# A change to a kernel

A Trainium2 kernel in Tile for eight cores. Each change is traced through the code before it is run; then its result is given, and at the end why.

## The inputs

From the reference program:

~~~python
kernel_name = 'mk_seq_preln_d1_jaxref_r8_167e5a'
~~~

The reference program's inputs, by name, type and shape, before any split over the cores:

~~~text
L0_attn_x: bfloat16 [2, 1024, 128]
L0_attn_Wq: bfloat16 [128, 128]
L0_attn_bq: bfloat16 [128]
L0_attn_Wk: bfloat16 [128, 128]
L0_attn_bk: bfloat16 [128]
L0_attn_Wv: bfloat16 [128, 128]
L0_attn_bv: bfloat16 [128]
L0_attn_Wo: bfloat16 [128, 128]
L0_attn_bo: bfloat16 [128]
L0_attn_rel_emb: bfloat16 [32, 16]
L0_ffn_router_w: bfloat16 [8, 128]
L0_ffn_router_b: bfloat16 [8]
L0_ffn_w1: bfloat16 [8, 128, 512]
L0_ffn_b1: bfloat16 [8, 512]
L0_ffn_w2: bfloat16 [8, 512, 128]
L0_ffn_b2: bfloat16 [8, 128]
L0_ffn_gamma: bfloat16 [128]
L0_ffn_beta: bfloat16 [128]
~~~

## The kernel

This version passes the check below.

~~~python
import math
import numpy as np
import ml_dtypes
from contextlib import ExitStack
from concourse import mybir
import concourse.bass as bass
from concourse.libnrt import PhysicalAddress, get_dma_mask_from_physical, logical_to_physical_core_id
F32 = mybir.dt.float32
BF = mybir.dt.bfloat16
ACT = mybir.ActivationFunctionType
ALU = mybir.AluOpType
AX = mybir.AxisListType
P = 128
NH = 16
SCALE = 8 ** -0.5
HEADROOM = 24.0
EARLY = ((4, 30.0), (16, 14.0))
SLOPE = 1.5
EPS = 1e-5
LFLOOR = 1e-30
MASKED = -1e30
ALL_GOOD = 0x45800000
def input_shard_spec():
    return {"L0_attn_x": ("core_a", None, None)}
def _bucket(n):
    n = np.maximum(n, 0)
    large = 16 + (
        np.log(np.maximum(n, 1).astype(np.float32) / np.float32(16)) / math.log(128 / 16) * 16
    ).astype(np.int32)
    return np.where(n < 16, n, np.minimum(large, 31))
def _bf_consts():
    ident = np.eye(P)
    rev = np.eye(P)[::-1]
    blk = np.zeros((P, P))
    for r in range(P):
        if r % 16 < 8:
            blk[r, 16 * (r // 16) + 8] = -SLOPE
    return np.concatenate([ident, rev, blk], 1).astype(ml_dtypes.bfloat16)
def _center():
    return (np.eye(P) - 1.0 / P).astype(ml_dtypes.bfloat16)
def _onehot():
    onehot = np.zeros((32, 256))
    for u in range(0, 256):
        onehot[_bucket(np.array(255 - u)), u] += 1.0
        onehot[31, u] -= 1.0
    return onehot.astype(ml_dtypes.bfloat16)
def _shift_rows():
    t = np.ones((8, 2, P))
    t[:, 1] = 0.0
    for r in (0, 4):
        for rows, extra in reversed(EARLY):
            t[r, 1, P - rows:] = extra / HEADROOM
    return t.reshape(16, P).astype(ml_dtypes.bfloat16)
def _sel_table():
    p = np.arange(P)
    t = np.zeros((8, P, 18), np.float32)
    for r in range(8):
        j = r % 4
        for v in (1, 2, 3):
            t[r, :, 2 * (v - 1)] = j >= v
            t[r, :, 2 * (v - 1) + 1] = j < v
            t[r, :, 12 + 2 * (v - 1)] = 0.0 if j >= v else MASKED
            t[r, :, 13 + 2 * (v - 1)] = 0.0 if j < v else MASKED
    t[:, :, 8] = (p % 16 == 8) | (p % 16 == 9)
    t[:, :, 11] = 1.0 - t[:, :, 8]
    t[:, :, 9] = p % 32 < 16
    t[:, :, 10] = p % 32 >= 16
    return t.reshape(8 * P, 18)
def kernel(tc, ins, outs):
    nc = tc.nc
    x = ins["L0_attn_x"]
    out = outs[0]
    bfc_d = nc.inline_tensor(_bf_consts(), name="bfc")
    oh_d = nc.inline_tensor(_onehot(), name="ohc")
    cc_d = nc.inline_tensor(_center(), name="ccc")
    hx_d = nc.inline_tensor(_shift_rows(), name="hxc")
    sel_d = nc.inline_tensor(_sel_table(), name="selc")
    with tc.sbuf_pool(name="sb", bufs=1) as sb, tc.sbuf_pool(name="wk", bufs=4) as wk, \
            tc.psum_pool(name="ps", bufs=1) as ps, \
            tc.tile_pool(name="dr", bufs=1, space=bass.MemoryType.DRAM) as dr, tc.manual_schedule():
        def stile(dt=F32):
            return ps.tile([P, 1024 if dt == F32 else 2048], dt, name="S" if dt == F32 else "Sb", tag="S", bufs=3)
        def mtile(dt=F32):
            return ps.tile([P, 512 if dt == F32 else 1024], dt, name="m" if dt == F32 else "mb", tag="m")
        T = nc.tensor.transpose
        vec, act, pool = nc.vector, nc.scalar, nc.gpsimd
        def mm(o, l, r, start=False):
            nc.tensor.matmul(o, lhsT=l, rhs=r, start=start, stop=True, skip_group_check=True)
        xt = [sb.tile([P, 4, P], BF, name="xt%d" % h) for h in range(2)]
        xv = x[0].rearrange("(t p) d -> p t d", p=P)
        def xload(e, h, k):
            e.dma_start(out=xt[h][:, 2 * k:2 * k + 2, :], in_=xv[:, 4 * h + 2 * k:4 * h + 2 * k + 2, :])
        bfc = sb.tile([P, 384], BF, name="bfc_s")
        onehot = sb.tile([32, 256], BF, name="onehot")
        hx = sb.tile([2, P], BF, name="hx")
        wqk = sb.tile([P, 4, P], BF, name="wqk")
        bqrow = sb.tile([2, NH, 16], BF, name="bqrow")
        vec.memset(bqrow[:], 0.0)
        vec.memset(bqrow[:, :, 8:9], HEADROOM)
        emb = sb.tile([32, NH], BF, name="emb")
        act.preload_act_table_set("natural_log_exp_and_others")
        xload(nc.sync, 1, 0)
        xload(act, 1, 1)
        xload(nc.sync, 0, 0)
        xload(act, 0, 1)
        nc.sync.dma_start(out=bfc[:], in_=bfc_d[:, :])
        act.dma_start(out=wqk[:, 0, :], in_=ins["L0_attn_Wk"][:, :])
        nc.sync.dma_start(out=wqk[:, 1, :], in_=ins["L0_attn_Wq"][:, :])
        pool.dma_start(out=emb[:], in_=ins["L0_attn_rel_emb"][:, :])
        nc.sync.dma_start(out=bqrow[0:1, :, 0:8], in_=ins["L0_attn_bq"].rearrange("(o h d) -> o h d", o=1, d=8))
        act.dma_start(out=onehot[:], in_=oh_d[:, :])
        PE, SP, POOL = mybir.EngineType.PE, mybir.EngineType.SP, mybir.EngineType.Pool
        wz = sb.tile([P, P], BF, name="wz")
        vec.memset(wz[:], 0.0)
        zero = sb.tile([P, 256], BF, name="zero")
        vec.memset(zero[:], 0.0)
        k0 = stile()
        xps = stile(BF)
        S0 = stile()
        def busy(t, n):
            for _ in range(n):
                mm(t, wz[:], zero[:], start=True)
        busy(S0[:, 0:256], 16)
        pid = nc.partition_id(engines=[PE, SP, POOL])
        j = nc.snap(pid % 4, engines=[PE, SP, POOL])
        names = ["B0", "B4", "A0", "V2", "V3", "V1", "B1", "B3", "B2"]
        slot = {n: i for i, n in enumerate(names)}
        kbq = {"B4": 3 - j, "B3": 4 - j, "B2": 5 - j, "B1": 6 - j, "B0": 7 - j, "V2": 1 - ((j + 4) // 6),
               "V3": (j + 1) // 4, "V1": (j + 2) % 3, "A0": j}
        kof = {n: nc.snap(kbq[n] * P, engines=[PE]) for n in names}
        mq = mtile()
        mm(mq[:, 510:512], wz[:], wz[:, 0:2], start=True)
        sel = sb.tile([P, 18], F32, name="sel")
        nc.sync.dma_start(out=sel[:], in_=sel_d[bass.ds(pid * P, P), :])
        nc.sync.dma_start(out=hx[:], in_=hx_d[bass.ds(pid * 2, 2), :])
        nc.sync.dma_start(out=wqk[:, 2, :], in_=ins["L0_attn_Wv"][:, :])
        ident = bfc[:, 0:128]
        rev = bfc[:, 128:256]
        blk = bfc[:, 256:384]
        epsb = sb.tile([P, 2], F32, name="epsb")
        vec.memset(epsb[:, 0:1], EPS)
        vec.memset(epsb[:, 1:2], 1e-20)
        wT = sb.tile([P, 2, 2, 8, 16], BF, name="wT")
        vec.memset(wT[:], 0.0)
        ones = sb.tile([P, 256], BF, name="ones")
        vec.memset(ones[:], 1.0)
        er_d = dr.tile([NH, 640], BF, name="er_d")
        nc.sync.dma_start(out=er_d[:, 384:640], in_=ones[0:NH, :])
        V = sb.tile([P, 9, NH, 9], BF, name="V")
        pool.memset(V[:, :, :, 8:9], 1.0)
        er = sb.tile([NH, 384], BF, name="er")
        pool.memset(er[:, 256:384], 0.0)
        lr = sb.tile([NH, 384], F32, name="lr")
        pool.memset(lr[:, 256:384], MASKED)
        fl = sb.tile([P, 2, NH, 9], BF, name="fl")
        pool.memset(fl[:], 0.0)
        pool.memset(fl[:, :, :, 8:9], LFLOOR / P)
        W = xps[:, 1536:1792]
        erps = xps[0:NH, 1024:1536].bitcast(F32)
        wsq = sb.tile([P, 2, 8, 16], BF, name="wsq")
        pool.memset(wsq[:], 0.0)
        embp = sb.tile([32, NH], BF, name="embp")
        LB = sb.tile([P, 2, P], BF, name="LB")
        wn = sb.tile([P, 2], F32, name="wn")
        xna = sb.tile([P, 8, P], BF, name="xna")
        xnf = xna[:].rearrange("p t d -> p (t d)")
        st = [sb.tile([P, 4, 6], F32, name="st%d" % h) for h in range(2)]
        mv = [sb.tile([P, 4, 2], F32, name="mv%d" % h) for h in range(2)]
        lv = [sb.tile([P, 4], F32, name="lv%d" % h) for h in range(2)]
        rs = [sb.tile([P, 4], F32, name="rs%d" % h) for h in range(2)]
        def stats(h, ts):
            for t in ts:
                vec.bn_stats(out=st[h][:, t, :], in_=xt[h][:, t, :])
        def aggr(h):
            for t in range(4):
                vec.bn_aggr(out=mv[h][:, t, :], in_=st[h][:, t, :])
        def rstd(h):
            act.activation(lv[h][:], mv[h][:, :, 1], ACT.Ln, bias=epsb[:, 0:1])
            act.activation(rs[h][:], lv[h][:], ACT.Exp, scale=-0.5)
        def apply_(e, h, t):
            e.tensor_scalar(out=xna[:, 4 * h + t, :], in0=xt[h][:, t, :], scalar1=mv[h][:, t, 0:1],
                            scalar2=rs[h][:, t:t + 1], op0=ALU.subtract, op1=ALU.mult)
        eps_ = ps.tile([P, 512], F32, name="eps_", tag="O")
        QB = [mq[:, 0:P], eps_[:, 0:P]]
        k0v = k0[:, 0:256].rearrange("p (c n) -> p c n", c=2)
        tB0 = k0[:, 512:640].bitcast(BF)
        K = sb.tile([P, 2, 9 * P], BF, name="K")
        xT = sb.tile([P, 10 * P], BF, name="xT")
        wvT = sb.tile([P, P], BF, name="wvT")
        xTq0 = sb.tile([P, P], BF, name="xTq0")
        QM = sb.tile([P, 2, 2, 2, P], BF, name="QM")
        absB0 = sb.tile([P, P], mybir.dt.int32, name="absB0")
        absB1 = sb.tile([P, P], BF, name="absB1")
        absBv = [absB0[:].bitcast(BF).rearrange("p (q w) -> p q w", w=2)[:, :, 1], absB1[:]]
        absA = sb.tile([P, 2, P], mybir.dt.int32, name="absA")
        absAv = absA[:].rearrange("p c q -> p (c q)").bitcast(BF).rearrange("p (c q w) -> p c q w", c=2, w=2)
        def qproj(dst, xq):
            for c in range(2):
                mm(dst[c], wT[:, 1, c].rearrange("p h d -> p (h d)"), xq)
        def qshift(dst, ab):
            for c in range(2):
                mm(dst[c], LB[:, c, :], ab[c])
        bqf = bqrow[:].rearrange("o h d -> o (h d)")
        stats(1, range(4))
        aggr(1)
        stats(0, range(3))
        rstd(1)
        apply_(pool, 1, 3)
        for t in range(3):
            apply_(vec, 1, t)
        T(W[:, 0:P], wqk[:, 0, :], ident)
        for dst, fn in ((wT[:, 0, :, :, 0:8], ACT.Copy), (wsq[:, :, :, 0:8], ACT.Square)):
            act.activation(dst, W[:, 0:P].rearrange("p (c h d) -> p c h d", c=2, d=8), fn)
        stats(0, range(3, 4))
        aggr(0)
        pool.tensor_copy(out=embp[:].rearrange("b (g c l) -> b g c l", g=4, c=2),
                         in_=emb[:].rearrange("b (c g l) -> b g c l", c=2, g=4))
        for c in range(2):
            mm(eps_[:, 384 + c:385 + c], wsq[:, c].rearrange("p h d -> p (h d)"), ones[:, 0:1], start=(c == 0))
        act.activation(wn[:], eps_[:, 384:386], ACT.Ln, bias=epsb[:, 1:2])
        T(W[:, P:2 * P], wqk[:, 1, :], ident)
        act.activation(wT[:, 1, :, :, 0:8], W[:, P:2 * P].rearrange("p (c h d) -> p c h d", c=2, d=8), ACT.Copy)
        act.activation(wn[:], wn[:], ACT.Exp, scale=0.5)
        mm(QB[0], bqf[0:1, 0:P], ones[0:1, 0:P])
        T(tB0[:, 0:P], xnf[:, bass.ds(kof["B0"], P)], rev)
        T(tB0[:, P:2 * P], xnf[:, bass.ds(kof["B0"], P)], ident)
        mm(QB[1], bqf[0:1, P:2 * P], ones[0:1, 0:P])
        busy(S0[:, 0:256], 3)
        vec.tensor_copy(out=xT[:, 0:2 * P], in_=tB0)
        for c in range(2):
            vec.tensor_scalar(out=LB[:, c, :], in0=blk, scalar1=wn[:, c:c + 1], scalar2=None, op0=ALU.mult)
        qproj(QB, xT[:, 0:P])
        rstd(0)
        def tslot(n):
            i = slot[n]
            T(xps[:, (i - 1) * P:i * P], xnf[:, bass.ds(kof[n], P)], ident)
        def kproj(ps_, s0, s1, start=True):
            for c in range(2):
                mm(ps_[:, c], wT[:, 0, c].rearrange("p h d -> p (h d)"), xT[:, (s0 + 1) * P:(s1 + 1) * P], start=start)
        def kevac(dst0, dst1, src):
            vec.tensor_scalar(out=K[:, :, dst0 * P:dst1 * P], in0=src, scalar1=sel[:, 8:9], scalar2=None, op0=ALU.add)
        kproj(k0v, 0, 1)
        mm(erps, embp[:], onehot[:], start=True)
        busy(S0[:, 0:256], 2)
        apply_(pool, 0, 3)
        apply_(vec, 0, 0)
        vec.tensor_single_scalar(out=absB0[:], in_=QB[0].bitcast(mybir.dt.int32), scalar=0x7FFFFFFF,
                                 op=ALU.bitwise_and)
        act.activation(absB1[:], QB[1], ACT.Abs)
        act.activation(er[:, 0:256], erps, ACT.Exp, scale=SCALE)
        qshift(QB, absBv)
        busy(S0[:, 0:256], 3)
        apply_(vec, 0, 1)
        apply_(vec, 0, 2)
        act.activation(K[:, :, 0:P], k0v, ACT.Identity, bias=sel[:, 8:9])
        lmask = sel[:, 9:11]
        vec.tensor_tensor(out=QM[:, 1, :, 0, :], in0=QB[0].unsqueeze(1).to_broadcast([P, 2, P]),
                          in1=lmask.unsqueeze(2).to_broadcast([P, 2, P]), op=ALU.mult)
        for l in range(2):
            act.activation(QM[:, 1, l, 1], QB[1], ACT.Copy, scale=sel[:, 9 + l:10 + l])
        for n in names[1:3]:
            tslot(n)
        T(xps[:, 2 * P:3 * P], xnf[:, bass.ds(kof["A0"], P)], rev)
        vec.tensor_copy(out=xT[:, 2 * P:4 * P], in_=xps[:, 0:2 * P])
        vec.tensor_copy(out=xTq0[:], in_=xps[:, 2 * P:3 * P])
        act.activation(lr[:, 0:256], erps, ACT.Copy, scale=SCALE)
        Ss, Ps = {}, {}
        def qslot(n, g, c):
            if n[0] == "B":
                return QM[32 * g:32 * g + 32, 1, :, c, :]
            if n[0] == "V":
                return QV[32 * g:32 * g + 32, int(n[1]) - 1, :, c, :]
            return QM[32 * g:32 * g + 32, 0, :, c, :]
        def S_(i):
            n = names[i]
            Ss[i, 0], Ss[i, 1] = S0 if i == 0 and not Ss else stile(), stile()
            busy(Ss[i, 0][:, 0:256], 2 if i else 0)
            for c in range(2):
                for g in range(4):
                    mm(Ss[i, g // 2][:, (g % 2) * 512 + c * 256:(g % 2) * 512 + (c + 1) * 256],
                       K[32 * g:32 * g + 32, c, i * P:(i + 1) * P], qslot(n, g, c), start=(c == 0))
        def exp_(i, hp):
            Pt = wk.tile([P, 8, P], BF, name="Pt", bufs=12)
            act.activation(Pt[:].rearrange("p h q -> p (h q)"), Ss[i, hp][:], ACT.Exp)
            Ps[i, hp] = Pt
        def mul_(i, hp):
            n = names[i]
            if n == "V1":
                e = EV[:, hp * 8:hp * 8 + 8, :]
            elif n == "B1":
                e = E[:, hp * 8:hp * 8 + 8, 0:128]
            else:
                e = E[:, hp * 8:hp * 8 + 8, 128:256]
            Pm = wk.tile([P, 8, P], BF, name="Pm")
            vec.tensor_tensor(out=Pm[:], in0=Ps[i, hp][:], in1=e, op=ALU.mult)
            Ps[i, hp] = Pm
        def vchunk(s0, s1):
            vb = mtile()
            vproj(vb, s0, s1)
            vevac(vb, s0, s1)
        def PV(i, hp):
            n = names[i]
            for k in range(8):
                gi, c, l = k // 4, (k // 2) % 2, k % 2
                h = c * 8 + (hp * 2 + gi) * 2 + l
                if n[0] == "V":
                    o_ap, rhs = O[:, :, h, :], VV[:, int(n[1]) - 1, h, :, :]
                else:
                    o_ap, rhs = O[:, 0 if n[0] == "A" else 1, h, :], V[:, i, h, :]
                mm(o_ap, Ps[i, hp][:, k, :], rhs)
        def kpair_mm(s0, kp):
            kpv = kp[:].rearrange("p (c n) -> p c n", c=2)
            kproj(kpv, s0, s0 + 2)
            return kpv
        def kpair(s0):
            kevac(s0, s0 + 2, kpair_mm(s0, mtile()))
        def otile(dt=F32):
            return ps.tile([P, 512 if dt == F32 else 1024], dt, name="o" if dt == F32 else "ob", tag="O")
        S_(0)
        exp_(0, 0)
        qa = otile()
        QAp = qa[:, 0:256].rearrange("p (c q) -> p c q", c=2)
        QA = [QAp[:, 0], QAp[:, 1]]
        kp1 = mtile()
        K1 = kp1[:, 0:256].rearrange("p (c n) -> p c n", c=2)
        K2 = kp1[:, 256:512].rearrange("p (c n) -> p c n", c=2)
        kproj(K1, 1, 2)
        kevac(1, 2, K1)
        for c in range(2):
            mm(QA[c], bqf[0:2, c * P:(c + 1) * P], hx[:], start=(c == 0))
        qproj(QA, xTq0[:])
        vec.tensor_single_scalar(out=absA[:], in_=QAp.bitcast(mybir.dt.int32), scalar=0x7FFFFFFF, op=ALU.bitwise_and)
        kproj(K2, 2, 3)
        exp_(0, 1)
        S_(1)
        kevac(2, 3, K2)
        qshift(QA, [absAv[:, 0, :, 1], absAv[:, 1, :, 1]])
        vec.tensor_tensor(out=QM[:, 0], in0=QAp.unsqueeze(1).to_broadcast([P, 2, 2, P]),
                          in1=lmask.unsqueeze(2).unsqueeze(3).to_broadcast([P, 2, 2, P]), op=ALU.mult)
        xp2 = mtile(BF)
        for i in range(3, 9):
            T(xp2[:, (i - 3) * P:(i - 2) * P], xnf[:, bass.ds(kof[names[i]], P)], ident)
        T(xp2[:, 6 * P:7 * P], wqk[:, 2, :], ident)
        vec.tensor_copy(out=xT[:, 4 * P:7 * P], in_=xp2[:, 0:3 * P])
        vec.tensor_copy(out=wvT[:], in_=xp2[:, 6 * P:7 * P])
        vec.tensor_copy(out=xT[:, 7 * P:10 * P], in_=xp2[:, 3 * P:6 * P])
        exp_(1, 0)
        S_(2)
        kp3 = kpair_mm(3, otile())
        kevac(3, 4, kp3[:, :, 0:P])
        kevac(4, 5, kp3[:, :, P:2 * P])
        exp_(1, 1)
        nc.sync.dma_start(out=er_d[:, 0:384], in_=er[:])
        E = sb.tile([P, NH, 256], BF, name="E")
        EV = sb.tile([P, NH, P], BF, name="EV")
        er_ap = er_d[:, :]
        far = nc.snap(384 - ((j + 3) // 4) * 384, engines=[SP])
        for q4 in range(4):
            nc.sync.dma_start(
                out=E[:, q4 * 4:q4 * 4 + 4, :],
                in_=bass.AP(tensor=er_ap.tensor, offset=er_ap.offset + q4 * 4 * 640,
                            ap=[[1, P], [640, 4], [1, 256]]))
        nc.sync.dma_start(out=EV[:], in_=bass.AP(tensor=er_ap.tensor, offset=er_ap.offset + far,
                                                ap=[[1, P], [640, NH], [1, P]]))
        def vproj(ps_, s0, s1):
            for s in range(s0, s1):
                mm(ps_[:, (s - s0) * P:(s - s0 + 1) * P], xT[:, (s + 1) * P:(s + 2) * P], wvT[:], start=(s == s0))
        def vevac(ps_, s0, s1):
            vec.tensor_copy(out=V[:, s0:s1, :, 0:8],
                            in_=ps_[:, 0:(s1 - s0) * P].rearrange("p (s h d) -> p s h d", s=s1 - s0, d=8))
        VV = sb.tile([P, 3, NH, 2, 9], BF, name="VV")
        QV = sb.tile([P, 3, 2, 2, P], BF, name="QV")
        QMf = QM[:].rearrange("p x l c q -> p (x l c q)")
        def vv(v):
            for y in range(2):
                pool.tensor_scalar(out=VV[:, v - 1, :, y, :], in0=V[:, slot["V%d" % v]],
                                   scalar1=sel[:, 2 * (v - 1) + y:2 * (v - 1) + y + 1], scalar2=None, op0=ALU.mult)
        def qv_(v):
            isb = 1 - (j + 4 - v) // 4
            pool.tensor_copy(out=QV[:, v - 1].rearrange("p l c q -> p (l c q)"), in_=QMf[:, bass.ds(isb * 512, 512)])
        va = mtile()
        vproj(va, 1, 5)
        for v in (2, 3, 1):
            qv_(v)
        y_d = nc.dram_tensor("y_gather", [2, 1024, P], BF)
        res_d = y_d[:, :, :]
        nc.sync.dma_start(out=wqk[:, 3, :], in_=ins["L0_attn_Wo"][:, :])
        cen = sb.tile([P, P], BF, name="cen")
        nc.sync.dma_start(out=cen[:], in_=cc_d[:, :])
        xr = sb.tile([P, 2, P], BF, name="xr")
        nc.sync.dma_start(out=xr[:, 0, :], in_=x[0, bass.ds(j * P, P), :])
        nc.sync.dma_start(out=xr[:, 1, :], in_=x[0, bass.ds((7 - j) * P, P), :])
        w2 = sb.tile([P, 4, P], BF, name="w2")
        nc.sync.dma_start(out=w2[:], in_=ins["L0_ffn_w2"][0].rearrange("(f p) d -> p f d", p=P))
        bcol = sb.tile([P, 2], BF, name="bcol")
        nc.sync.dma_start(out=bcol[:, 0:1], in_=ins["L0_attn_bv"].rearrange("(p o) -> p o", o=1))
        nc.sync.dma_start(out=bcol[:, 1:2], in_=ins["L0_attn_bo"].rearrange("(p o) -> p o", o=1))
        rows = sb.tile([1, 6, P], BF, name="rows")
        nc.sync.dma_start(out=rows[:, 1, :], in_=ins["L0_ffn_b2"][0].rearrange("(o d) -> o d", o=1))
        nc.sync.dma_start(out=rows[:, 2:6, :].rearrange("o f d -> o (f d)"),
                          in_=ins["L0_ffn_b1"][0].rearrange("(o d) -> o d", o=1))
        w1 = sb.tile([P, 512], BF, name="w1")
        nc.sync.dma_start(out=w1[:], in_=ins["L0_ffn_w1"][0])
        gb = sb.tile([P, 3, P], BF, name="gb")
        nc.sync.dma_start(out=gb[:, 0, :], in_=ins["L0_ffn_gamma"][:].partition_broadcast(P))
        nc.sync.dma_start(out=gb[:, 1, :], in_=ins["L0_ffn_beta"][:].partition_broadcast(P))
        nc.sync.dma_start(out=gb[:, 2, :], in_=ins["L0_attn_bo"][:].partition_broadcast(P))
        nc.sync.dma_start(out=res_d.flatten().rearrange("(p r f) -> p r f", p=P, r=8),
                          in_=zero[:].unsqueeze(1).to_broadcast([P, 8, 256]))
        LE = sb.tile([P, NH, 256], F32, name="LE")
        lr_d = dr.tile([NH, 384], F32, name="lr_d")
        nc.sync.dma_start(out=lr_d[:, :], in_=lr[:])
        lr_ap = lr_d[:, :]
        nc.sync.dma_start(out=LE[:], in_=bass.AP(tensor=lr_ap.tensor, offset=lr_ap.offset,
                                                 ap=[[1, P], [384, NH], [1, 256]]))
        exp_(2, 0)
        S_(3)
        vevac(va, 1, 5)
        vv(2)
        vv(3)
        kp5 = kpair_mm(5, otile())
        exp_(2, 1)
        mul_(0, 0)
        kevac(5, 7, kp5)
        vw = mtile()
        vproj(vw, 0, 1)
        exp_(3, 0)
        S_(4)
        vevac(vw, 0, 1)
        vc = mtile()
        vproj(vc, 5, 9)
        vevac(vc, 5, 9)
        vv(1)
        mul_(0, 1)
        O = otile()[:, 0:2 * NH * 9].rearrange("p (x h d) -> p x h d", x=2, h=NH)
        mm(O.rearrange("p x h d -> p (x h d)"), ones[:, 0:P], fl[:].rearrange("p x h d -> p (x h d)"), start=True)
        PV(1, 0)
        PV(1, 1)
        kp7 = kpair_mm(7, mtile())
        exp_(3, 1)
        exp_(4, 0)
        S_(5)
        PV(0, 0)
        PV(3, 0)
        mul_(2, 0)
        kevac(7, 9, kp7)
        PV(0, 1)
        exp_(4, 1)
        exp_(5, 0)
        S_(6)
        mul_(2, 1)
        PV(3, 1)
        wops = mtile()
        woTc = sb.tile([P, P], BF, name="woTc")
        woT = sb.tile([P, 3, P], BF, name="woT")
        mm(wops[:, 256:384], wqk[:, 3, :], cen[:], start=True)
        wob = wops[:, 0:192].bitcast(BF)
        T(wob[:, 0:P], wqk[:, 3, :], ident)
        for xx in range(2):
            T(wob[:, (1 + xx) * P:(2 + xx) * P], xr[:, xx, :], ident)
        PV(4, 0)
        PV(2, 0)
        bvw = sb.tile([P, 2, P], BF, name="bvw")
        pool.tensor_copy(out=bvw[:], in_=bcol[:].unsqueeze(2).to_broadcast([P, 2, P]))
        w2c = sb.tile([P, 4, P], BF, name="w2c")
        w2m = sb.tile([P, 5], F32, name="w2m")
        vec.tensor_reduce(out=w2m[:, 0:4], in_=w2[:], axis=AX.X, op=ALU.add)
        b2c = sb.tile([1, P], BF, name="b2c")
        vec.tensor_reduce(out=w2m[0:1, 4:5], in_=rows[:, 1, :], axis=AX.X, op=ALU.add)
        pool.tensor_scalar(out=w2m[:, 0:4], in0=w2m[:, 0:4], scalar1=1.0 / P, scalar2=None, op0=ALU.mult)
        pool.tensor_scalar(out=w2m[0:1, 4:5], in0=w2m[0:1, 4:5], scalar1=1.0 / P, scalar2=None, op0=ALU.mult)
        pool.tensor_tensor(out=w2c[:], in0=w2[:], in1=w2m[:, 0:4].unsqueeze(2).to_broadcast([P, 4, P]),
                           op=ALU.subtract)
        bsum = sb.tile([P, P], F32, name="bsum")
        pool.tensor_tensor(out=bsum[:], in0=gb[:, 1, :], in1=gb[:, 2, :], op=ALU.add)
        base = sb.tile([P, 2, P], F32, name="base")
        pool.tensor_scalar(out=b2c[:], in0=rows[:, 1, :], scalar1=w2m[0:1, 4:5], scalar2=None, op0=ALU.subtract)
        exp_(5, 1)
        mul_(5, 0)
        vec.tensor_copy(out=woT[:].rearrange("p t d -> p (t d)"), in_=wob)
        vec.tensor_copy(out=woTc[:], in_=wops[:, 256:384])
        PV(4, 1)
        exp_(6, 0)
        S_(7)
        PV(2, 1)
        mul_(5, 1)
        PV(5, 0)
        PV(5, 1)
        exp_(6, 1)
        mul_(6, 0)
        res = sb.tile([P, 2, P], BF, name="res")
        res2 = sb.tile([P, 2, P], BF, name="res2")
        good = sb.tile([P, 2, NH], BF, name="good")
        rls, rr, xbs, hTs, zs, e2, xcs, sqs, srow, onTs = {}, {}, {}, {}, {}, {}, {}, {}, {}, {}
        def t_good(xx):
            g = wk.tile([P, NH], BF, name="g")
            pool.tensor_scalar(out=g[:], in0=rls[xx][:], scalar1=1e-33, scalar2=None, op0=ALU.is_ge)
            g2 = wk.tile([P, NH], BF, name="g2")
            pool.tensor_scalar(out=g2[:], in0=rls[xx][:], scalar1=1e26, scalar2=None, op0=ALU.is_le)
            pool.tensor_tensor(out=good[:, xx, :], in0=g[:], in1=g2[:], op=ALU.mult)
        def t_count(dst):
            mm(dst, ones[:, 0:1], good[:].rearrange("p x h -> p (x h)"), start=True)
            return dst
        fl_ = sb.tile([1, 1], F32, name="flag")
        def t_junk(cnt):
            junk = wk.tile([1, 2 * NH], F32, name="junk")
            act.activation(junk[:], cnt, ACT.Copy, accum_out=fl_[:])
        def t_bad(engines):
            return nc.values_load(fl_[0:1, 0:1].bitcast(mybir.dt.int32), engines=engines,
                                  skip_runtime_bounds_check_because="compared only")
        def t_const_xc(xx, xc_):
            mm(xc_, cen[:], woT[:, 1 + xx, :], start=True)
            mm(xc_, cen[:], bvw[:, 1, :])
            mm(xc_, woTc[:], bvw[:, 0, :])
        def t_x1(xx, x1):
            mm(x1, onTs[xx][:], woT[:, 0, :], start=True)
        def t_norm(xx, t1, start=False):
            rl = wk.tile([P, NH], F32, name="rl")
            vec.reciprocal(out=rl[:], in_=O[:, xx, :, 8])
            rls[xx] = rl
            on = wk.tile([P, NH, 8], BF, name="on")
            vec.tensor_tensor(out=on[:], in0=O[:, xx, :, 0:8], in1=rl[:].unsqueeze(2).to_broadcast([P, NH, 8]),
                              op=ALU.mult)
            mm(t1, on[:].rearrange("p h d -> p (h d)"), rev, start=start)
        def t_wo(xx, t1, xc_):
            onT = onTs[xx] = wk.tile([P, P], BF, name="onT")
            vec.tensor_copy(out=onT[:], in_=t1)
            mm(xc_, woTc[:], onT[:])
        def t_xc(xx, xc_, eng):
            tT = xcs[xx] = wk.tile([P, P], BF, name="tT")
            sq = sqs[xx] = wk.tile([P, P], BF, name="sq")
            if eng is act:
                act.activation(sq[:], xc_, ACT.Square)
            vec.tensor_copy(out=tT[:], in_=xc_)
            if eng is vec:
                vec.tensor_tensor(out=sq[:], in0=tT[:], in1=tT[:], op=ALU.mult)
        def t_var(xx, row, start=True):
            mm(row, ones[:, 0:1], sqs[xx][:], start=start)
        def t_s(xx, row):
            lg = wk.tile([1, P], F32, name="lgr")
            act.activation(lg[:], row, ACT.Ln, scale=1.0 / P, bias=epsb[0:1, 0:1])
            srow[xx] = wk.tile([1, P], BF, name="srow")
            act.activation(srow[xx][:], lg[:], ACT.Exp, scale=0.5)
        def t_e2d(xx, col):
            e2[xx] = wk.tile([P, 1], F32, name="e2")
            vec.tensor_scalar(out=e2[xx][:], in0=col, scalar1=EPS / P, scalar2=EPS * EPS, op0=ALU.mult, op1=ALU.add)
        def t_e2(xx, col, read=True):
            mm(col, sqs[xx][:], ones[:, 0:1], start=True)
            if read:
                t_e2d(xx, col)
        def t_xb(xx, x1):
            xb = wk.tile([P, P], F32, name="xb")
            vec.tensor_tensor(out=xb[:], in0=x1, in1=base[:, xx, :], op=ALU.add)
            xbs[xx] = xb
        def t_ffn1(xx, hps):
            for f in range(4):
                mm(hps[f // 2][:, (f % 2) * P:(f % 2 + 1) * P], w1[:, f * P:(f + 1) * P], xcs[xx][:], start=(f % 2 == 0))
        def t_hb(xx, hps):
            for f in range(4):
                mm(hps[f // 2][:, (f % 2) * P:(f % 2 + 1) * P], rows[:, 2 + f, :], srow[xx][:])
        def t_relua(xx, hps, u):
            hT = hTs[xx, u] = wk.tile([P, 2, P], BF, name="hT%d" % u)
            act.activation(hT[:].rearrange("p f q -> p (f q)"), hps[u], ACT.Relu)
        def t_reluv(xx, hps, u):
            hT = hTs[xx, u] = wk.tile([P, 2, P], BF, name="hT%d" % u)
            vec.tensor_scalar(out=hT[:].rearrange("p f q -> p (f q)"), in0=hps[u], scalar1=0.0, scalar2=None,
                              op0=ALU.max)
        def t_relu(xx, hps):
            t_relua(xx, hps, 0)
            t_reluv(xx, hps, 1)
        def t_b2(xx, yp, start=True):
            mm(yp, srow[xx][:], b2c[:], start=start)
        def t_yp0(xx, yp, start=False):
            mm(yp, xcs[xx][:], ident, start=start)
        def t_ffn2(xx, yp, u=None):
            for f in range(4) if u is None else (2 * u, 2 * u + 1):
                mm(yp, hTs[xx, f // 2][:, f % 2, :], w2c[:, f, :])
        def t_ss(xx, yp):
            ss = rr[xx] = wk.tile([P, 1], F32, name="ss")
            y2 = wk.tile([P, P], BF, name="y2")
            act.activation(y2[:], yp, ACT.Square, accum_out=ss[:])
        def t_lg(xx):
            lg = wk.tile([P, 1], F32, name="lg")
            act.activation(lg[:], rr[xx][:], ACT.Ln, scale=1.0 / P, bias=e2[xx][:])
            rr[xx] = lg
        def t_r(xx):
            r = wk.tile([P, 1], F32, name="r")
            act.activation(r[:], rr[xx][:], ACT.Exp, scale=-0.5)
            rr[xx] = r
        def t_z(xx, yp):
            z = wk.tile([P, P], F32, name="z")
            vec.tensor_tensor(out=z[:], in0=yp, in1=gb[:, 0, :], op=ALU.mult)
            zs[xx] = z
        def t_res(xx, to=None):
            vec.scalar_tensor_tensor(out=(to or res)[:, xx, :], in0=zs[xx][:], scalar=rr[xx][:], in1=xbs[xx][:],
                                     op0=ALU.mult, op1=ALU.add)
        mA = mtile()
        t1A, xcA, x1A, vA = mA[:, 0:128], mA[:, 128:256], mA[:, 256:384], mA[:, 384:512]
        t_const_xc(0, xcA)
        exp_(7, 0)
        S_(8)
        gather = ExitStack()
        cc = gather.enter_context(
            tc.collective(replica_groups=[list(range(8))], shared_outs=[res_d], sems=2))
        t_norm(0, t1A)
        mul_(6, 1)
        PV(6, 0)
        hpA = stile()
        busy(hpA[:, 0:256], 2)
        t_wo(0, t1A, xcA)
        exp_(7, 1)
        mm(vA, bvw[:, 0, :], woT[:, 0, :], start=True)
        PV(7, 0)
        PV(6, 1)
        t_good(0)
        t_xc(0, xcA, vec)
        vec.tensor_tensor(out=bsum[:], in0=vA, in1=bsum[:], op=ALU.add)
        for xx in range(2):
            pool.tensor_tensor(out=base[:, xx, :], in0=xr[:, xx, :], in1=bsum[:], op=ALU.add)
        exp_(8, 0)
        AB = stile()
        hpsA, ypA = [hpA[:, 0:256], hpA[:, 512:768]], hpA[:, 256:384]
        PV(7, 1)
        PV(8, 0)
        t_ffn1(0, hpsA)
        busy(AB[:, 0:256], 1)
        t_var(0, vA[0:1, :])
        ypB = AB[:, 512:512 + P]
        exp_(8, 1)
        PV(8, 1)
        t_e2(0, mA[:, 128:129], False)
        t_s(0, vA[0:1, :])
        xcB = AB[:, 0:128]
        t_const_xc(1, xcB)
        TB = stile()
        t1B, x1B = TB[:, 0:128], TB[:, 128:256]
        busy(TB[:, 512:768], 2)
        t_norm(1, t1B, True)
        t_hb(0, hpsA)
        t_wo(1, t1B, xcB)
        t_reluv(0, hpsA, 0)
        t_reluv(0, hpsA, 1)
        t_x1(1, x1B)
        t_x1(0, x1A)
        t_good(1)
        t_xc(1, xcB, act)
        busy(TB[:, 512:768], 1)
        t_var(1, mA[0:1, 0:128])
        t_s(1, mA[0:1, 0:128])
        t_yp0(0, ypA, True)
        t_ffn2(0, ypA)
        t_xb(0, x1A)
        t_e2d(0, mA[:, 128:129])
        hb2 = otile()
        hpsB = [TB[:, 512:768], hb2[:, 0:256]]
        t_ffn1(1, hpsB)
        t_e2(1, AB[:, 768:769], False)
        cnt = t_count(AB[0:1, 800:832])
        t_e2d(1, AB[:, 768:769])
        t_b2(0, ypA, False)
        t_hb(1, hpsB)
        t_junk(cnt)
        t_relu(1, hpsB)
        t_ss(0, ypA)
        t_z(0, ypA)
        t_lg(0)
        t_r(0)
        t_xb(1, x1B)
        t_res(0)
        t_b2(1, ypB)
        t_yp0(1, ypB)
        t_ffn2(1, ypB)
        t_ss(1, ypB)
        t_z(1, ypB)
        ssB = rr[1]
        t_lg(1)
        t_r(1)
        bad = t_bad([PE, mybir.EngineType.Activation, mybir.EngineType.DVE])
        t_res(1)
        with tc.If(bad != ALL_GOOD):
            LV = sb.tile([P, NH, P], F32, name="LV")
            vec.tensor_scalar(out=LV[:], in0=LE[:, :, 0:128], scalar1=sel[:, 0:1], scalar2=None, op0=ALU.mult)
            near = {"A0": LE[:, :, 128:256], "B0": LE[:, :, 128:256], "B1": LE[:, :, 0:128], "V1": LV[:]}
            SL = sb.tile([P, 8, P], F32, name="SL")
            def logits(i, hp):
                src = Ss[i, hp][:].rearrange("p (h q) -> p h q", h=8)
                if names[i] in near:
                    vec.tensor_tensor(out=SL[:], in0=src, in1=near[names[i]][:, hp * 8:hp * 8 + 8, :], op=ALU.add)
                    src = SL[:]
                return src
            vec.tensor_scalar(out=QMf, in0=QMf, scalar1=sel[:, 11:12], scalar2=None, op0=ALU.mult)
            QVf = QV[:].rearrange("p v l c q -> p v (l c q)")
            QVa = QV[:].rearrange("p v l c q -> p (v l c q)")
            vec.tensor_scalar(out=QVa, in0=QVa, scalar1=sel[:, 11:12], scalar2=None, op0=ALU.mult)
            top = sb.tile([P, 2, 2, 8, P], F32, name="top")
            vec.memset(top[:], MASKED)
            for i, n in enumerate(names):
                S_(i)
                for hp in range(2):
                    src = logits(i, hp)
                    for xx in range(2):
                        cur = top[:, xx, hp]
                        if n[0] == "V":
                            c0 = 12 + 2 * (int(n[1]) - 1) + xx
                            vec.scalar_tensor_tensor(out=cur, in0=src, scalar=sel[:, c0:c0 + 1], in1=cur,
                                                     op0=ALU.add, op1=ALU.max)
                        elif (n[0] == "B") == (xx == 1):
                            vec.tensor_tensor(out=cur, in0=src, in1=cur, op=ALU.max)
            identf = sb.tile([P, P], F32, name="identf")
            vec.tensor_copy(out=identf[:], in_=ident)
            mx = sb.tile([P, 2, 2, 8], F32, name="mx")
            nm = sb.tile([P, 2, 2, 8, 16], BF, name="nm")
            vec.memset(nm[:], 0.0)
            for xx in range(2):
                for hp in range(2):
                    tt = stile()
                    for k in range(8):
                        T(tt[:, k * P:(k + 1) * P], top[:, xx, hp, k, :], identf[:])
                    vec.tensor_reduce(out=mx[:, xx, hp, :], in_=tt[:].rearrange("p (h k) -> p h k", h=8), axis=AX.X,
                                      op=ALU.max)
                    for c in range(2):
                        for gi in range(2):
                            vec.tensor_scalar(out=nm[:, xx, c, hp * 4 + gi * 2:hp * 4 + gi * 2 + 2, 8],
                                              in0=mx[:, xx, hp, gi * 4 + c * 2:gi * 4 + c * 2 + 2], scalar1=-1.0,
                                              scalar2=None, op0=ALU.mult)
            nmT = stile(BF)
            for xx in range(2):
                for c in range(2):
                    T(nmT[:, (2 * xx + c) * P:(2 * xx + c + 1) * P], nm[:, xx, c].rearrange("p h d -> p (h d)"), ident)
            for xx in range(2):
                for c in range(2):
                    for l in range(2):
                        vec.scalar_tensor_tensor(out=QM[:, xx, l, c, :], in0=nmT[:, (2 * xx + c) * P:(2 * xx + c + 1) * P],
                                                 scalar=sel[:, 9 + l:10 + l], in1=QM[:, xx, l, c, :], op0=ALU.mult,
                                                 op1=ALU.add)
            for v in range(3):
                vec.tensor_scalar(out=QVf[:, v], in0=QMf[:, 512:1024], scalar1=sel[:, 2 * v + 1:2 * v + 2], scalar2=None,
                                  op0=ALU.mult)
                vec.scalar_tensor_tensor(out=QVf[:, v], in0=QMf[:, 0:512], scalar=sel[:, 2 * v:2 * v + 1],
                                         in1=QVf[:, v], op0=ALU.mult, op1=ALU.add)
            O = otile()[:, 0:2 * NH * 9].rearrange("p (x h d) -> p x h d", x=2, h=NH)
            mm(O.rearrange("p x h d -> p (x h d)"), ones[:, 0:P], fl[:].rearrange("p x h d -> p (x h d)"), start=True)
            for i in range(9):
                S_(i)
                for hp in range(2):
                    Pt = wk.tile([P, 8, P], BF, name="Pt", bufs=12)
                    act.activation(Pt[:], logits(i, hp), ACT.Exp)
                    Ps[i, hp] = Pt
                    PV(i, hp)
            for xx in range(2):
                tf = [stile() for _ in range(3)]
                t1, xc_, v_ = (tf[0][:, k * P:(k + 1) * P] for k in range(3))
                x1, yp = tf[1][:, 0:P], tf[1][:, 512:512 + P]
                hps = [tf[2][:, 0:256], tf[2][:, 512:768]]
                t_const_xc(xx, xc_)
                t_norm(xx, t1)
                t_wo(xx, t1, xc_)
                t_x1(xx, x1)
                t_xc(xx, xc_, act)
                t_var(xx, v_[0:1, :])
                t_s(xx, v_[0:1, :])
                t_e2(xx, t1[:, 0:1])
                t_xb(xx, x1)
                t_ffn1(xx, hps)
                t_hb(xx, hps)
                t_relu(xx, hps)
                t_b2(xx, yp)
                t_yp0(xx, yp)
                t_ffn2(xx, yp)
                t_ss(xx, yp)
                t_lg(xx)
                t_z(xx, yp)
                t_r(xx)
                t_res(xx, res2)
        for arm in tc.SwitchCoreId([mybir.EngineType.Pool]):
            rank = arm.logical % 8
            node = arm.node_id_4
            total = 0
            for r in range(8):
                src = logical_to_physical_core_id(arm.logical - rank + r, node)
                dst = logical_to_physical_core_id(arm.logical - rank, node)
                mask = get_dma_mask_from_physical(src, dst)
                total += mask.bit_count()
                if r == rank:
                    mine, peer = mask, PhysicalAddress.from_phys(dst, node_id=node)
            with tc.If(t_bad([POOL]) != ALL_GOOD):
                pool.tensor_copy(out=res[:], in_=res2[:])
            for xx in (0, 1):
                row = (rank % 4 if xx == 0 else 7 - rank % 4) * P
                cc.remote_dma(res_d[rank // 4, row:row + P, :], res[:, xx, :], remote_sem=cc.sems[xx],
                              pid=peer.pnc, routing_id=peer.rid, dma_engine_mask=mine)
                if rank == 0:
                    cc.wait_inc(cc.sems[xx], total, acquire=[res_d[:, 512 * xx:512 * (xx + 1), :]])
        gather.close()
        nc.values_load(ssB[0:1, 0:1].bitcast(mybir.dt.int32), engines=[SP],
                       skip_runtime_bounds_check_because="not used")
        with tc.If(pid == 0):
            for xx in (0, 1):
                nc.sync.dma_start(out=out[:, 512 * xx:512 * (xx + 1), :], in_=res_d[:, 512 * xx:512 * (xx + 1), :])
~~~

## The check

Each version is built for the chip and then run in the instruction-level simulator with its race detector on. The run must end, and the outputs must be finite and agree with the reference within bounds. A version can fail by a data race, a semaphore race, a deadlock, NaN or inf, wrong values, a read of memory that it has not written, or a refusal by the build. The simulator fills memory that was never written with NaN and refuses most reads of bytes that still belong to an earlier tile. Tile gives a tile its slot at its first write; tiles of one tag take their slots in the order in which the code first writes them, while other ready work may be reordered; a deadlock over slots is found when the kernel is built.

## Change 1, to the kernel above

~~~diff
--- before.py
+++ after.py
@@ -148,6 +148,8 @@
         nc.sync.dma_start(out=er_d[:, 384:640], in_=ones[0:NH, :])
         V = sb.tile([P, 9, NH, 9], BF, name="V")
         pool.memset(V[:, :, :, 8:9], 1.0)
+        VS = sb.tile([P, NH, 9], BF, name="VS")
+        pool.memset(VS[64:128, :, 8:9], 1.0)
         er = sb.tile([NH, 384], BF, name="er")
         pool.memset(er[:, 256:384], 0.0)
         lr = sb.tile([NH, 384], F32, name="lr")
@@ -271,43 +273,79 @@
             if n[0] == "V":
                 return QV[32 * g:32 * g + 32, int(n[1]) - 1, :, c, :]
             return QM[32 * g:32 * g + 32, 0, :, c, :]
-        def S_(i):
+        def S_(i, packed=True):
             n = names[i]
             Ss[i, 0], Ss[i, 1] = S0 if i == 0 and not Ss else stile(), stile()
             busy(Ss[i, 0][:, 0:256], 2 if i else 0)
+            if packed and n == "B0":
+                for c in range(2):
+                    for g in range(4):
+                        mm(Ss[i, g // 2][:, (g % 2) * 512 + c * P:(g % 2) * 512 + (c + 1) * P],
+                           K[32 * g:32 * g + 32, c, i * P:(i + 1) * P], qslot(n, g, c)[:, :, 0:64], start=(c == 0))
+                return
+            if packed and n == "A0":
+                for hp in range(2):
+                    for c in range(2):
+                        for g in (2 * hp, 2 * hp + 1):
+                            St = Ss[i, hp][:, (g % 2) * 512 + c * 256:(g % 2) * 512 + (c + 1) * 256]
+                            St = St.rearrange("p (l q) -> p l q", l=2)
+                            mm(St[:, :, 0:64], K[32 * g:32 * g + 32, c, i * P:(i + 1) * P], qslot(n, g, c)[:, :, 0:64],
+                               start=(c == 0))
+                        for g in (2 * hp, 2 * hp + 1):
+                            St = Ss[i, hp][:, (g % 2) * 512 + c * 256:(g % 2) * 512 + (c + 1) * 256]
+                            St = St.rearrange("p (l q) -> p l q", l=2)
+                            mm(St[0:64, :, 64:128], K[32 * g:32 * g + 32, c, i * P:i * P + 64],
+                               qslot(n, g, c)[:, :, 64:128])
+                            mm(St[64:128, :, 64:128], K[32 * g:32 * g + 32, c, 0:64], qslot("B0", g, c)[:, :, 64:128])
+                return
             for c in range(2):
                 for g in range(4):
                     mm(Ss[i, g // 2][:, (g % 2) * 512 + c * 256:(g % 2) * 512 + (c + 1) * 256],
                        K[32 * g:32 * g + 32, c, i * P:(i + 1) * P], qslot(n, g, c), start=(c == 0))
         def exp_(i, hp):
             Pt = wk.tile([P, 8, P], BF, name="Pt", bufs=12)
-            act.activation(Pt[:].rearrange("p h q -> p (h q)"), Ss[i, hp][:], ACT.Exp)
+            if names[i] == "B0":
+                act.activation(Pt[:, :, 0:64].rearrange("p (b h) q -> p b h q", b=2),
+                               Ss[i, hp][:].rearrange("p (b x) -> p b x", b=2)[:, :, 0:256].rearrange(
+                                   "p b (h q) -> p b h q", h=4), ACT.Exp)
+            else:
+                act.activation(Pt[:].rearrange("p h q -> p (h q)"), Ss[i, hp][:], ACT.Exp)
             Ps[i, hp] = Pt
         def mul_(i, hp):
             n = names[i]
+            w = 64 if n == "B0" else P
             if n == "V1":
                 e = EV[:, hp * 8:hp * 8 + 8, :]
             elif n == "B1":
                 e = E[:, hp * 8:hp * 8 + 8, 0:128]
             else:
-                e = E[:, hp * 8:hp * 8 + 8, 128:256]
+                e = E[:, hp * 8:hp * 8 + 8, 128:128 + w]
             Pm = wk.tile([P, 8, P], BF, name="Pm")
-            vec.tensor_tensor(out=Pm[:], in0=Ps[i, hp][:], in1=e, op=ALU.mult)
+            vec.tensor_tensor(out=Pm[:, :, 0:w], in0=Ps[i, hp][:, :, 0:w], in1=e, op=ALU.mult)
             Ps[i, hp] = Pm
         def vchunk(s0, s1):
             vb = mtile()
             vproj(vb, s0, s1)
             vevac(vb, s0, s1)
-        def PV(i, hp):
+        def PV(i, hp, packed=True):
             n = names[i]
             for k in range(8):
                 gi, c, l = k // 4, (k // 2) % 2, k % 2
                 h = c * 8 + (hp * 2 + gi) * 2 + l
+                Pk = Ps[i, hp][:, k, :]
+                if packed and n == "B0":
+                    mm(O[0:64, 1, h, :], Pk[:, 0:64], V[:, i, h, :])
+                    continue
+                if packed and n == "A0":
+                    mm(O[0:64, 0, h, :], Pk[:, 0:64], V[:, i, h, :])
+                    mm(O[64:128, 0, h, :], Pk[0:64, 64:128], V[0:64, i, h, :])
+                    mm(O[64:128, 1, h, :], Pk[64:128, 64:128], VS[64:128, h, :])
+                    continue
                 if n[0] == "V":
                     o_ap, rhs = O[:, :, h, :], VV[:, int(n[1]) - 1, h, :, :]
                 else:
                     o_ap, rhs = O[:, 0 if n[0] == "A" else 1, h, :], V[:, i, h, :]
-                mm(o_ap, Ps[i, hp][:, k, :], rhs)
+                mm(o_ap, Pk, rhs)
         def kpair_mm(s0, kp):
             kpv = kp[:].rearrange("p (c n) -> p c n", c=2)
             kproj(kpv, s0, s0 + 2)
@@ -329,10 +367,10 @@
         for c in range(2):
             mm(QA[c], bqf[0:2, c * P:(c + 1) * P], hx[:], start=(c == 0))
         qproj(QA, xTq0[:])
+        exp_(0, 1)
+        S_(1)
         vec.tensor_single_scalar(out=absA[:], in_=QAp.bitcast(mybir.dt.int32), scalar=0x7FFFFFFF, op=ALU.bitwise_and)
         kproj(K2, 2, 3)
-        exp_(0, 1)
-        S_(1)
         kevac(2, 3, K2)
         qshift(QA, [absAv[:, 0, :, 1], absAv[:, 1, :, 1]])
         vec.tensor_tensor(out=QM[:, 0], in0=QAp.unsqueeze(1).to_broadcast([P, 2, 2, P]),
@@ -362,6 +400,8 @@
                             ap=[[1, P], [640, 4], [1, 256]]))
         nc.sync.dma_start(out=EV[:], in_=bass.AP(tensor=er_ap.tensor, offset=er_ap.offset + far,
                                                 ap=[[1, P], [640, NH], [1, P]]))
+        lr_d = dr.tile([NH, 384], F32, name="lr_d")
+        nc.sync.dma_start(out=lr_d[:, :], in_=lr[:])
         def vproj(ps_, s0, s1):
             for s in range(s0, s1):
                 mm(ps_[:, (s - s0) * P:(s - s0 + 1) * P], xT[:, (s + 1) * P:(s + 2) * P], wvT[:], start=(s == s0))
@@ -382,6 +422,7 @@
         vproj(va, 1, 5)
         for v in (2, 3, 1):
             qv_(v)
+        pool.tensor_copy(out=E[64:128, :, 192:256], in_=E[64:128, :, 128:192])
         y_d = nc.dram_tensor("y_gather", [2, 1024, P], BF)
         res_d = y_d[:, :, :]
         nc.sync.dma_start(out=wqk[:, 3, :], in_=ins["L0_attn_Wo"][:, :])
@@ -408,8 +449,6 @@
         nc.sync.dma_start(out=res_d.flatten().rearrange("(p r f) -> p r f", p=P, r=8),
                           in_=zero[:].unsqueeze(1).to_broadcast([P, 8, 256]))
         LE = sb.tile([P, NH, 256], F32, name="LE")
-        lr_d = dr.tile([NH, 384], F32, name="lr_d")
-        nc.sync.dma_start(out=lr_d[:, :], in_=lr[:])
         lr_ap = lr_d[:, :]
         nc.sync.dma_start(out=LE[:], in_=bass.AP(tensor=lr_ap.tensor, offset=lr_ap.offset,
                                                  ap=[[1, P], [384, NH], [1, 256]]))
@@ -424,9 +463,11 @@
         kevac(5, 7, kp5)
         vw = mtile()
         vproj(vw, 0, 1)
+        mm(vw[64:128, P:2 * P], xT[:, P:P + 64], wvT[:])
         exp_(3, 0)
         S_(4)
         vevac(vw, 0, 1)
+        vec.tensor_copy(out=VS[64:128, :, 0:8], in_=vw[64:128, P:2 * P].rearrange("p (h d) -> p h d", d=8))
         vc = mtile()
         vproj(vc, 5, 9)
         vevac(vc, 5, 9)
@@ -695,7 +736,7 @@
             top = sb.tile([P, 2, 2, 8, P], F32, name="top")
             vec.memset(top[:], MASKED)
             for i, n in enumerate(names):
-                S_(i)
+                S_(i, False)
                 for hp in range(2):
                     src = logits(i, hp)
                     for xx in range(2):
@@ -741,12 +782,12 @@
             O = otile()[:, 0:2 * NH * 9].rearrange("p (x h d) -> p x h d", x=2, h=NH)
             mm(O.rearrange("p x h d -> p (x h d)"), ones[:, 0:P], fl[:].rearrange("p x h d -> p (x h d)"), start=True)
             for i in range(9):
-                S_(i)
+                S_(i, False)
                 for hp in range(2):
                     Pt = wk.tile([P, 8, P], BF, name="Pt", bufs=12)
                     act.activation(Pt[:], logits(i, hp), ACT.Exp)
                     Ps[i, hp] = Pt
-                    PV(i, hp)
+                    PV(i, hp, False)
             for xx in range(2):
                 tf = [stile() for _ in range(3)]
                 t1, xc_, v_ = (tf[0][:, k * P:(k + 1) * P] for k in range(3))
~~~

### Trace

1. The hunks, in order.
 - New SBUF tile `VS`; Pool sets column 8 of partitions 64..127 to 1.0.
 - `S_` gains packed forms: B0 writes 64 query columns; A0 writes its own scores plus a B0 quarter in partitions 64..127.
 - `exp_`, `mul_` and `PV` get 64-wide B0 forms. `PV` for A0 issues three matmuls per head into `O`.
 - `exp_(0, 1)` and `S_(1)` move ahead of the `absA` operation and `kproj(K2, 2, 3)`.
 - The `lr_d` allocation and its store move earlier on SP.
 - Pool copies `E[64:128, :, 128:192]` to `E[64:128, :, 192:256]`.
 - `vw` gets a second matmul; VectorE copies it into `VS`.
 - The fallback passes `False` to `S_` and `PV`.

2. Does dropping half of B0 lose valid keys? Queries are reversed by `rev`. `E[p,h,u]` holds `er[p+u]`, and the diagonal uses u = 128+q', so entries with p+q' > 127 are zero. For q' in 0..63 all 128 keys may matter. For q' in 64..127 only keys 0..63 can. The first group is B0's 64-wide block; the second is the quarter put into A0's tile. In A0 itself, keys 64..127 with q' 64..127 have p+q' >= 128, so the quarter that is replaced was fully masked. Coverage is complete.

3. Is the mask for the moved quarter right? At partition 64+p and column 192+x the needed factor is `E[p,192+x]` = `er[192+p+x]`. The Pool copy supplies `E[64+p,128+x]` = `er[64+p+128+x]`, the same index. B0's `mul_` reads only 128:192, B1 reads 0:128, V1 reads `EV`, and the fallback reads `LE`. No other reader sees the altered columns. Source and destination columns are disjoint, and both operands are SBUF, legal for Pool.

4. PSUM layout of packed B0. With g=0, c=0 the output is columns 0..127, with `start=True`; c=1 gives 128..255, with bits clear, so it overwrites. The l,q order gives l*64+q. `exp_` takes columns 0:256 of each of two banks as b=2, h=4, q=64, so index 4b+2c+l equals k in `PV`. Its output fills `Pt[:, :, 0:64]`; `mul_` and `PV` read exactly those 64. No unwritten column is read.

5. Packed A0 in PSUM. For hp=0, g=0, c=0, `St` is columns 0..255 of bank 0; g=1 uses columns 512..767, the next bank. The first matmul has `start=True`, M=128, so it clears all four quadrants of its bank. The later 64-column pieces land at columns 64..127 of each l on partitions 0..63 and 64..127, disjoint from what was written. c=1 finds clear bits and overwrites. Last trip hp=1, g=3, c=1 writes columns 768..1023 of the second tile. All 1024 columns of both tiles are written before `exp_(2, hp)`.

6. Do row tiles share a bank there? Operands start at partition 32g, and each g has its own bank (`(g % 2) * 512` in `Ss[i, g // 2]`). Pieces at `St[0:64]` and `St[64:128]` use one row tile and two column tiles, on disjoint partitions. The Trainium skill's PSUM page allows different column tiles in one bank at once. This place holds.

7. `VS`: `vproj(vw, 0, 1)` starts the bank with M=128 in columns 0..127. The added matmul uses `xT[:, P:P + 64]`, which is slot 0's first 64 keys, into partitions 64..127, columns 128..255, with clear bits, so it overwrites. VectorE copies columns 0:8 per head; Pool wrote column 8. `PV(2, 0)` comes later. Every byte of `VS[64:128]` read has a writer.

8. The moved `S_(1)`: its first tile takes the `xps` slot, whose last readers (`xTq0`, `lr`) precede it; its second takes `S0`'s, released by `exp_(0, 0)`. K slot 1 comes from `kevac(1, 2, K1)`, and QM's B half was written earlier. `kproj(K2, 2, 3)` now queues behind `S_(1)` on TensorE, but nothing `S_(1)` needs depends on it. No cycle. The `lr` store reads bytes that ScalarE and Pool wrote earlier, and `LE` still loads after it.

9. Packed `PV`, A0, k=0: h=0 for hp=0. The matmuls are
 `mm(O[0:64, 0, h, :], Pk[:, 0:64], V[:, i, h, :])`, K=128, partitions 0..63;
 `mm(O[64:128, 0, h, :], Pk[0:64, 64:128], V[0:64, i, h, :])`, array rows 0..63, output partitions 64..127;
 `mm(O[64:128, 1, h, :], Pk[64:128, 64:128], VS[64:128, h, :])`, array rows 64..127, output partitions 64..127.
 `O` is 2*16*9 = 288 fp32, 1152 bytes, one bank. The second and third are adjacent, in different row tiles, and write the same bank and the same quadrants at different columns (0..8 and 144..152 for h=0).

10. Does anything order those two? They use disjoint array rows, so the third's weights can be pulled ahead and the two can run concurrently. The PSUM page says different row tiles may not access one bank at the same time, that software must synchronise them, and that such writes into one bank × quadrant collide, with an error from 4 columns per matmul; here N is 9. `mm` adds no wait, and two TensorE matmuls get only queue order, which does not cover row tiles. The K=128 matmul sits between heads, not between this pair. At k=7 and for hp=1 the pair repeats: 16 pairs in all.

11. Could the passing kernel already contain such a pair? `S_` gives each g its own bank. `t_hb` and the `bqf` matmuls have small K at array row 0, sharing rows with their K=128 neighbours. No disjoint-row pair in one bank is found there, so this pattern is new.

12. The fallback uses the full forms with full V and K, so it is unaffected. `O` starts with a K=128, M=128 matmul, so accumulation bits on partitions 64..127 are set for the new writes. Values agree if the writes are serial.

13. Weighing: arithmetic, masks, slots and first writes hold. The one fault found is the unsynchronised row-tile pair in A0's `PV`, a PSUM bank conflict. Whether the check models row-tile concurrency within TensorE cannot be settled from the printed lines; if it does not, the version should pass. The forecast is a bank conflict at the first A0 `PV`, held with moderate confidence.

Verdict before the run: it fails with a data race (chance of passing: 45 in 100).

### Result

The version failed with a data race.

~~~text
concourse.bass_interp.WorkerRaceCondition: Worker process crashed during simulation: 1 (exit code 1), 2 (exit code 1), 3 (exit code 1), 4 (exit code 1), 5 (exit code 1), 6 (exit code 1), 7 (exit code 1), 8 (exit code 1)
Worker 1 raised bass_rust.PsumBankConflict: PSUM bank conflict (core 0): PE WRITE(o_561) and the earlier PE WRITE(o_561) both use PSUM bank 7, partitions 64-95, and nothing orders them: the earlier instruction is PE instruction #446 and engine PE is only synchronized with PE instructions through #330. PSUM collision: two Tensor Engine matmuls from different row tiles (stationary operands at SBUF partitions 0 and 64, tiling mode 64x64) write the same PSUM bank quadrant (partitions 64-127 and 64-127) without ordering. The PE array runs different row tiles of one tiling mode concurrently; on trn2 [cut]
Prior Instruction I-667 :  PE Matmult out=[dt.float32@o_561_set+32768:[[512, 64], [1, 9]]] in=[dt.bfloat16@V_253_set+288:[[1296, 64], [1, 9]], dt.bfloat16@Pm_614_set+64:[[1024, 64], [1, 64]]] start_tensor_calc=False stop_tensor_calc=True tile_size=(64, 64) tile_position=(0, 64) ldweights=False  layer=timed_kernel
Current Instruction I-668 :  PE Matmult out=[dt.float32@o_561_set+32912:[[512, 64], [1, 9]]] in=[dt.bfloat16@VS_255_set+9216:[[144, 64], [1, 9]], dt.bfloat16@Pm_614_set+65600:[[1024, 64], [1, 64]]] start_tensor_calc=False stop_tensor_calc=True tile_size=(64, 64) tile_position=(64, 64) ldweights=False  layer=timed_kernel
Prior Instruction Traceback:
File "kernel.py", line 503, in kernel
PV(2, 0)
File "kernel.py", line 341, in PV
mm(O[64:128, 0, h, :], Pk[0:64, 64:128], V[0:64, i, h, :])
File "kernel.py", line 88, in mm
nc.tensor.matmul(o, lhsT=l, rhs=r, start=start, stop=True, skip_group_check=True)
E
~~~

## Trying a fix

Steps 9 and 10 found it. I-667 reads `V` on array rows 0..63 and I-668 reads `VS` on rows 64..127; both write `o_561`, bank 7, partitions 64-127, in `PV(2, 0)`. A repair needs one row tile for both products: a single K=128 matmul over a zero-padded `VS`. The message's end is cut.

~~~diff
--- before.py
+++ after.py
@@ -149,6 +149,7 @@
         V = sb.tile([P, 9, NH, 9], BF, name="V")
         pool.memset(V[:, :, :, 8:9], 1.0)
-        VS = sb.tile([P, NH, 9], BF, name="VS")
-        pool.memset(VS[64:128, :, 8:9], 1.0)
+        VS = sb.tile([P, NH, 2, 9], BF, name="VS")
+        vec.memset(VS[:], 0.0)
+        pool.memset(VS[64:128, :, 1, 8:9], 1.0)
         er = sb.tile([NH, 384], BF, name="er")
         pool.memset(er[:, 256:384], 0.0)
@@ -339,6 +340,5 @@
                 if packed and n == "A0":
                     mm(O[0:64, 0, h, :], Pk[:, 0:64], V[:, i, h, :])
-                    mm(O[64:128, 0, h, :], Pk[0:64, 64:128], V[0:64, i, h, :])
-                    mm(O[64:128, 1, h, :], Pk[64:128, 64:128], VS[64:128, h, :])
+                    mm(O[64:128, :, h, :], Pk[:, 64:128], VS[:, h, :, :])
                     continue
                 if n[0] == "V":
@@ -468,5 +468,6 @@
         S_(4)
         vevac(vw, 0, 1)
-        vec.tensor_copy(out=VS[64:128, :, 0:8], in_=vw[64:128, P:2 * P].rearrange("p (h d) -> p h d", d=8))
+        vec.tensor_copy(out=VS[64:128, :, 1, 0:8], in_=vw[64:128, P:2 * P].rearrange("p (h d) -> p h d", d=8))
+        pool.tensor_copy(out=VS[0:64, :, 0, :], in_=V[0:64, slot["A0"], :, :])
         vc = mtile()
         vproj(vc, 5, 9)
~~~

Every `PV` matmul into `O` now uses all 128 array rows, so no two row tiles meet there. The zero quarters of `VS` keep A0 and the moved B0 quarter apart, and `V` slot 2 is complete before Pool copies it. `VS` grows by 288 bytes per partition, which is small. On a chip, zero times an infinity would give NaN, but by the code the `good` test should reject such a row and take the fallback. A later fault hidden by this one remains possible. Chance of passing: 88 in 100.

The patched version passed the check.

The run confirms that one K=128 matmul in place of the two 64-row ones removes the pair; the version was not run on a chip. It cures the fault and keeps the packed forms. It gives up two separate 64-row pieces for a zero-padded `VS`, one more memset and a Pool copy. "A repair needs one row tile" is too strong: a separate bank, or a wait between the two, would also answer the rule. The NaN path into the fallback stays unproven.

## Why change 1 failed

The deciding rule is on the Trainium skill's PSUM page: different row tiles may not write one bank and quadrant at the same time, and software must order them. Before the change each A0 head was one matmul into `O` over all 128 array rows, so no second row tile wrote that bank.

A chip would be harmed too: that page gives error 1004 for such writes at four or more columns, and these have nine.

The trace in hindsight. Steps 9 and 10 decided it, and they hold. The recount agrees: 288 fp32 are 1152 bytes, and 8 heads times 2 halves give 16 pairs.

Step 13 left open whether the check models row-tile concurrency within TensorE; the result settles that it does. The patched version's pass supports step 13's view that masks, slots and first writes hold. Step 8's slot assignment for `S_(1)` rests on Tile's free pool, and neither run names the slots.

To carry over. When a full-height matmul is split into pieces whose stationary operands start at different partitions, check whether two pieces write the same PSUM bank and quadrant. Queue order and disjoint columns do not protect them. The same holds for any two matmuls from different row tiles of one tiling mode, whether or not they came from one split.
